# A change to a kernel

A Trainium2 kernel in raw Bass. Each change is traced through the code before it is run; then its result is given, and at the end why.

## The inputs

From the reference program:

~~~python
kernel_name = 'mk_adj_ffn_d1_adj_r2_c8e84a'
_drawn_inputs = setup_inputs
def setup_inputs(seed: int=0):
    np.random.seed(seed)
    _w = jnp.asarray
    def _rec_inputs():
        import jax
        import jax.numpy as jnp
        _gk = jax.random.key(seed)
        x = -0.0002928 + 1 * jax.random.normal(jax.random.fold_in(_gk, 1), (32, 256, 128), jnp.float32)
        _w = (1.0 + jnp.arange(256, dtype=jnp.float32)) ** (-0.5)
        _w = _w / _w.mean()
        _pij = jnp.clip(0.015625 * _w[:, None] * _w[None, :], 0.0, 1.0)
        _a = jax.random.uniform(jax.random.fold_in(_gk, 2), (32, 256, 256)) < _pij
        adj = _a.astype(jnp.int32)
        return (x, adj)
    x, adj = _rec_inputs()
    def _L0_gnn_setup():
        import jax, jax.numpy as jnp
        import numpy as np
        B, N, DIN, DOUT = (16, 512, 128, 128)
        NEG_SLOPE = 0.2
        key = jax.random.key(seed)
        k1, k2, k3, k4 = jax.random.split(key, 4)
        h = jax.random.normal(k1, (B, N, DIN), dtype=jnp.float32)
        adj_mask = jax.random.randint(k2, (B, N, N), 0, 2, dtype=jnp.int32)
        W = jax.random.normal(k3, (DOUT, DIN), dtype=jnp.float32) * (1.0 / np.sqrt(DIN))
        a = jax.random.normal(k4, (2 * DOUT,), dtype=jnp.float32) * (1.0 / np.sqrt(2 * DOUT))
        return {'h': h, 'adj_mask': adj_mask, 'W': W, 'a': a}
    _L0_gnn_all = _L0_gnn_setup()
    _L0_gnn_in = {k: v for k, v in _L0_gnn_all.items() if k in ('W', 'a')}
    del _L0_gnn_all
    def _L0_ffn_setup():
        import jax, jax.numpy as jnp
        import numpy as np
        TOP_K = 2
        LN_EPS = 1e-05
        key = jax.random.key(seed)
        ks = jax.random.split(key, 8)
        B, S, D, E, H = (16, 512, 128, 8, 512)
        x = jax.random.normal(ks[0], (B, S, D), dtype=jnp.float32)
        Wr = jax.random.normal(ks[1], (D, E), dtype=jnp.float32) * 0.1
        br = jnp.zeros((E,), dtype=jnp.float32)
        ln_g = jnp.ones((E, D), dtype=jnp.float32)
        ln_b = jnp.zeros((E, D), dtype=jnp.float32)
        W1 = jax.random.normal(ks[2], (E, D, H), dtype=jnp.float32) * (1.0 / np.sqrt(D))
        b1 = jnp.zeros((E, H), dtype=jnp.float32)
        W2 = jax.random.normal(ks[3], (E, H, D), dtype=jnp.float32) * (1.0 / np.sqrt(H))
        b2 = jnp.zeros((E, D), dtype=jnp.float32)
        return {'x': x, 'Wr': Wr, 'br': br, 'ln_g': ln_g, 'ln_b': ln_b, 'W1': W1, 'b1': b1, 'W2': W2, 'b2': b2}
    _L0_ffn_all = _L0_ffn_setup()
    _L0_ffn_in = {k: v for k, v in _L0_ffn_all.items() if k in ('Wr', 'br', 'ln_g', 'ln_b', 'W1', 'b1', 'W2', 'b2')}
    del _L0_ffn_all
    return {'x': x, 'adj': adj, 'L0_gnn_W': _L0_gnn_in['W'], 'L0_gnn_a': _L0_gnn_in['a'], 'L0_ffn_Wr': _L0_ffn_in['Wr'], 'L0_ffn_br': _L0_ffn_in['br'], 'L0_ffn_ln_g': _L0_ffn_in['ln_g'], 'L0_ffn_ln_b': _L0_ffn_in['ln_b'], 'L0_ffn_W1': _L0_ffn_in['W1'], 'L0_ffn_b1': _L0_ffn_in['b1'], 'L0_ffn_W2': _L0_ffn_in['W2'], 'L0_ffn_b2': _L0_ffn_in['b2']}
def setup_inputs(seed=0):
    import zlib
    import numpy as np
    out = dict(_drawn_inputs(seed))
    spreads = {'L0_ffn_br': (0.0, 0.1),
     'L0_ffn_ln_g': (1.0, 0.2),
     'L0_ffn_ln_b': (0.0, 0.1),
     'L0_ffn_b1': (0.0, 0.1),
     'L0_ffn_b2': (0.0, 0.1)}
    factors = {}
    for name, (base, spread) in spreads.items():
        noise = np.random.default_rng([zlib.crc32(name.encode()), seed]).standard_normal(out[name].shape)
        drawn = base * np.exp(spread * noise) if base else spread * noise
        out[name] = jnp.asarray(drawn.astype(out[name].dtype))
    for name, factor in factors.items():
        out[name] = (out[name] * factor).astype(out[name].dtype)
    return out
~~~

## The kernel

This version passes the check below. Parts that the changes do not touch are left out, as marked.

~~~python
from contextlib import ExitStack
import concourse.bass as bass
from concourse import mybir
F32 = mybir.dt.float32
F32R = mybir.dt.float32r
BF16 = mybir.dt.bfloat16
I32 = mybir.dt.int32
U32 = mybir.dt.uint32
ALU = mybir.AluOpType
ACT = mybir.ActivationFunctionType
AX_X = mybir.AxisListType.X
P = 128
EPS = 1e-5
SLOPE = 0.2
MASKED = -1e36
FLOOR = -1e31
TINY = 1e-30
TOPK = 2
SPILL = 256
class Chain:
    def __init__(self, engine, s, name, n, per_pass):
        self.engine, self.sem, self.name, self.base, self.per_pass, self.k = engine, s[name], name, n * per_pass, per_pass, 0
    def mark(self, ins):
        self.k += 1
        ins.then_inc(self.sem, 1)
    def wait(self):
        self.engine.wait_ge(self.sem, self.base + self.k)
    def waits(self):
        return self.name, self.base + self.k
# ... lines 30 to 33 left out
    def close(self):
        assert self.k == self.per_pass, (self.k, self.per_pass)
# ... lines 36 to 44 left out
            yield from g
class Step:
    def __init__(self, n, slots):
        self.n, self.i, self.u, self.known = n, n // slots, n % slots, True
    @staticmethod
    def of_loop(i, u, slots):
        st = Step(0, slots)
        st.i, st.u, st.known = i + u // slots, u % slots, False
        st.n = slots * i + u
        return st
    def late(self, k):
        return bool(not self.known or self.n >= k)
def gat_moe(nc, x, adj, gat_w, gat_a, wr, br, ln_g, ln_b, w1, b1, w2, b2, out):
    B, N, D = x.shape
    E, _, H = w1.shape
    assert D == P and N == 2 * P and E == 8 and H % P == 0
    HC = H // P
    GS = 2
    TS = GS * N // P
    STEPS = B // GS
    TOK = B * N
    NT = TOK // P
    W = N
    STAGES = 6
    PEELED = 8
    SLOTS2 = 4
    CONSTS = 16
    assert STEPS % 2 == 0 and STEPS > PEELED
    SLOTS = SPILL
    SC = SLOTS // P
    PB = 512 // SLOTS
    TILES = TOK * TOPK // SLOTS + E
    REGION = TOK + SLOTS
    SPARE = E * REGION
    SPARE_ROWS = E * SLOTS
    ROW = D + 4
    DEST, WGT = D, D + 1
    PRODUCTS = ((0, 0), (0, 1), (1, 0))
    ADDS = 16 * SC
    assert TILES % SLOTS2 == 0 and SLOTS2 % 2 == 0
    NP = HC + 3
    WCOLS = H + HC * D
    G_COL, B_COL, B1_COL, B2_COL = 0, 1, 2, 2 + HC
    rows_dram = nc.dram_tensor("rows_by_expert", [SPARE + SPARE_ROWS, ROW], F32, kind="Internal").ap()
    w_dram = nc.dram_tensor("split_weights", [E, P, 2 * WCOLS], F32, kind="Internal").ap()
# ... lines 90 to 93 left out
    with ExitStack() as ctx:
        def sb(name, shape, dt=F32):
            return ctx.enter_context(nc.sbuf_tensor(name, shape, dt))
        def sem(name):
            return ctx.enter_context(nc.semaphore(name))
        bank = [ctx.enter_context(nc.psum_tensor(f"bank{i}", [P, 512], F32)) for i in range(4)]
        pair = ctx.enter_context(nc.psum_tensor("pair", [P, 2, 512], F32))
        hid_a = ctx.enter_context(nc.psum_tensor("hid_a", [P, 2, 512], F32))
# ... lines 102 to 104 left out
        ps_logit = bank[3][:, 0:TS * E].rearrange("p (t e) -> p t e", e=E)
        ps_rank = hid_a[:, 1, 0:TS * E].rearrange("p (t e) -> p t e", e=E)
        ps_count = bank[0][:, 0:E]
        ps_xT = [bank[0], bank[3]]
        ps_hid = [pair, hid_a]
        ps_yT = bank[1]
        ps_y = bank[2]
        ident = sb("ident", [P, P])
        before = sb("before", [P, P], BF16)
        ones_bf = sb("ones_bf", [P, P], BF16)
        count_i = sb("count_i", [P, TILES], I32)
# ... lines 116 to 126 left out
        pcol = sb("pcol", [P, E, NP])
        raw = sb("raw", [P, WCOLS])
# ... lines 129 to 139 left out
        sc = sb("sc", [P, 2, TS, W])
# ... lines 141 to 145 left out
        ex = sb("ex", [P, 2, 2, TS, W])
# ... lines 147 to 149 left out
        PT = sb("PT", [P, GS, 2, W])
# ... lines 151 to 189 left out
        tile_change = sb("tile_change", [1, TILES])
        tile_spare = sb("tile_spare", [1, TILES])
        adds_t = sb("adds_t", [1, TILES])
        plan_added = sb("plan_added", [1, TILES], I32)
        rows = sb("rows", [P, SLOTS2, SC, ROW])
        meta = sb("meta", [P, SLOTS2, SC, 2])
        wexp = sb("wexp", [P, SLOTS2, 2, WCOLS])
        wpar = sb("wpar", [P, SLOTS2, NP])
        goes_to = sb("goes_to", [P, SLOTS2, SC], I32)
        x_split = sb("x_split", [P, 2, 2, SLOTS])
        hid_split = sb("hid_split", [P, 2, 2, HC, SLOTS])
        hid = ex_lo
        yT = sc[:, 0, 0:2]
        xe = sc[:, 0, 2]
        yw = sc[:, 1].rearrange("p t (c d) -> p t c d", c=SC)
        s = {n: sem(n) for n in (
            "small_loaded", "raw_loaded", "w_high_made", "w_split", "w_stored", "spare_filled", "consts", "wT_ready", "wT_copied", "wa_ready", "wa_copied",
# ... lines 207 to 211 left out
            "logits_read", "gap_made", "ew_made", "both_made", "rank_ready", "rank_read", "pos_made", "weights_made",
            "dest_made", "dest_next", "scattered0", "scattered1", "dve_a1", "dve_a2", "dve_b1", "dve_b2", "dve_c1", "dve_c2",
            "count_ready", "shift2_made", "dve_plan", "plan_made", "pads_written",
            "rows_in0", "rows_in1", "rows_in2", "rows_in3", "wexp_in0", "wexp_in1", "wexp_in2", "wexp_in3",
            "meta_made", "var1_made", "var2_made", "rstd1_made", "rstd2_made", "seen_final", "wa2_made", "xT_ready", "xe_made", "x_high_made", "x_split_made", "hid_high_made", "hid_split_made", "hid_ready", "gelu_made",
            "yT_ready", "yT_made", "y_ready", "yw_made", "y_added0", "y_added1", "x1_stored", "spill_zeroed")}
        count_regs = {}
        def wait_apart(engine, *waits):
            counts = []
            for j, (name, v) in enumerate(waits):
                if not isinstance(v, int):
                    key = (engine.engine, j)
                    if key not in count_regs:
                        count_regs[key] = engine.alloc_register(f"count{j}")
                    engine.reg_mov(count_regs[key], v)
                    v = engine.snap(count_regs[key])
                counts.append((name, v))
            engine.wait_ge(s["consts"], CONSTS)
            for name, v in counts:
                engine.wait_ge(s[name], v)
        def walk_part1(engine, run):
            for n in range(PEELED):
                run(*(Step(n - k, 2) if n >= k else None for k in range(STAGES)))
            with engine.Fori(PEELED // 2, STEPS // 2) as i:
                for u in range(2):
                    run(*(Step.of_loop(i, u - k, 2) for k in range(STAGES)))
            for n in range(STEPS, STEPS + STAGES - 1):
                run(*(Step(n - k, 2) if n - k < STEPS else None for k in range(STAGES)))
        def walk_part2(engine, run):
            for n in range(2 * SLOTS2):
                run(*(Step(n - k, SLOTS2) if n >= k else None for k in range(4)))
            with engine.Fori(2, TILES // SLOTS2) as i:
                for u in range(SLOTS2):
                    run(*(Step.of_loop(i, u - k, SLOTS2) for k in range(4)))
            for n in range(TILES, TILES + 3):
                run(*(Step(n - k, SLOTS2) if n - k < TILES else None for k in range(4)))
        block = ctx.enter_context(nc.Block())
        @block.sync
        def _(sp):
# ... lines 251 to 301 left out
            def load_tile(r):
                at = sp.value_load(plan_row[0:1, bass.ds(r.n, 1)], min_val=0, max_val=SPARE + SPARE_ROWS - SLOTS)
                ex = sp.value_load(plan_e[0:1, bass.ds(r.n, 1)], min_val=0, max_val=E - 1)
                if r.late(SLOTS2):
                    sp.wait_ge(s["meta_made"], r.n - (SLOTS2 - 1))
                    sp.wait_ge(s["xT_ready"], r.n - (SLOTS2 - 1))
                sp.dma_start(rows[:, r.u], rows_dram[bass.ds(at, SLOTS), :].rearrange("(p c) r -> p c r", c=SC))\
                  .then_inc(s[f"rows_in{r.u}"], 16)
                if r.late(SLOTS2):
                    wait_apart(sp, ("yT_made", r.n - (SLOTS2 - 1)))
                cond = None
                if r.late(SLOTS2):
                    cond = sp.value_load(plan_reload[0:1, bass.ds(r.n, 1)], min_val=0, max_val=1)
                sp.dma_start(wexp[:, r.u].rearrange("p h c -> p (h c)"),
                             w_dram[bass.ds(ex, 1)].rearrange("a p c -> p (a c)"), cond=cond)\
                  .then_inc(s[f"wexp_in{r.u}"], 16)
                sp.dma_start(wpar[:, r.u, :], pcol[:, bass.ds(ex, 1), :].rearrange("p a c -> p (a c)"))\
                  .then_inc(s[f"wexp_in{r.u}"], 16)
            for n in range(SLOTS2):
                load_tile(Step(n, SLOTS2))
            with sp.Fori(1, TILES // SLOTS2) as i:
                for u in range(SLOTS2):
                    load_tile(Step.of_loop(i, u, SLOTS2))
            for q in range(2):
                sp.wait_ge(s[f"y_added{q}"], ADDS * (TILES // 2))
        @block.gpsimd
        def _(pool):
            done = 0
            def built(ins):
                nonlocal done
                done += 1
                ins.then_inc(s["consts"], 1)
                pool.wait_ge(s["consts"], done)
# ... lines 335 to 342 left out
            built(pool.tensor_scalar(region0[:, :], iota_e[:, :], float(REGION), None, ALU.mult))
            built(pool.iota(count_i[:, 0:TILES], pattern=[[1, TILES]], base=0, channel_multiplier=0))
            built(pool.tensor_copy(iota_t[:, :], count_i[0:1, 0:TILES]))
            built(pool.iota(count_i[:, 0:TILES], pattern=[[ADDS, TILES // 2], [0, 2]], base=0, channel_multiplier=0))
            built(pool.tensor_copy(adds_t[:, :], count_i[0:1, 0:TILES]))
            built(pool.iota(count_i[:, 0:TS * TOPK], pattern=[[P, TS], [0, TOPK]], base=0, channel_multiplier=1))
            built(pool.tensor_copy(dest[:, :, :], count_i[:, 0:TS * TOPK].rearrange("p (t k) -> p t k", k=TOPK)))
# ... lines 350 to 359 left out
                pool.tensor_tensor(rstd1[:, st.u], var1[:, st.u], nhalf[:, 0], ALU.pow).then_inc(s["rstd1_made"], 1)
# ... lines 361 to 379 left out
            def run(z, a, b, c, d, e):
                if e:
                    send(e, range(1, TS))
                if z:
                    root1(z)
                if d:
                    address(d)
                if b:
                    root2(b)
                if d:
                    wait_apart(pool, ("xn_copied", d.n + 1), ("pos_made", d.n + 1), ("weights_made", d.n + 1))
                    send(d, range(1))
            walk_part1(pool, run)
            pool.wait_ge(s["plan_made"], 1)
            pool.wait_ge(s["x1_stored"], 16 * STEPS)
            pool.wait_ge(s["spill_zeroed"], 16)
            def send_y(r):
                waits = [("yw_made", r.n + 1)]
                if r.late(2):
                    waits.append((f"y_added{r.u % 2}", ADDS * (SLOTS2 // 2 * r.i + r.u // 2)))
                before_this = f"y_added{(r.u + 1) % 2}"
                if r.late(3):
                    waits.append((before_this, pool.value_load(plan_added[0:1, bass.ds(r.n - 1, 1)],
                                                               min_val=0, max_val=ADDS * TILES)))
                elif r.late(1):
                    waits.append((before_this, ADDS))
                wait_apart(pool, *waits)
                for c in range(SC):
                    pool.indirect_dma_start(
                        out=out[:, :],
                        out_offset=bass.IndirectOffsetOnAxis(ap=goes_to[:, r.u, c:c + 1], axis=0),
                        in_=yw[:, r.u, c, :], in_offset=None, compute_op=ALU.add).then_inc(s[f"y_added{r.u % 2}"], 16)
            walk_part2(pool, lambda r0, r1, r2, r3: r3 and send_y(r3))
        @block.scalar
        def _(act):
            act.wait_ge(s["wT_ready"], 1)
            act.copy(wcat[:, 0:D], ps_hnT[:, 0:D]).then_inc(s["wT_copied"], 1)
            def split_high(e):
                act.wait_ge(s["raw_loaded"], 32 * (e + 1))
                if e > 0:
                    act.wait_ge(s["w_stored"], 16 * e)
                act.copy(wexp[:, e % SLOTS2, 0].bitcast(F32R), raw[:, :]).then_inc(s["w_high_made"], 1)
            def exps(a, tiles):
                for t in tiles:
                    act.activation(ex_hi[:, a.u, t], sc[:, a.u, t], ACT.Exp, bias=bias_hi[:, a.u, t:t + 1])
# ... lines 425 to 488 left out
            walk_part1(act, run)
            def gelu(r, half):
                if half == 0:
                    act.wait_ge(s[f"wexp_in{r.u}"], 32 * (r.i + 1))
                    if r.late(2):
                        act.wait_ge(s["hid_split_made"], 2 * (r.n - 1))
                act.wait_ge(s["hid_ready"], HC // PB * r.n + half + 1)
                for c in range(half * PB, half * PB + PB):
                    last = act.activation(hid[:, r.u % 2, c], ps_hid[r.u % 2][:, c // PB, bass.ts(c % PB, SLOTS)],
                                          ACT.Gelu, bias=wpar[:, r.u, B1_COL + c:B1_COL + c + 1])
                last.then_inc(s["gelu_made"], 1)
            def run(r0, r1, r2, r3):
                if r1:
                    gelu(r1, 0)
                if r0:
                    act.wait_ge(s["xe_made"], r0.n + 1)
                    if r0.late(2):
                        act.wait_ge(s["hid_ready"], HC // PB * (r0.n - 1))
                    act.copy(x_split[:, r0.u % 2, 0].bitcast(F32R), xe).then_inc(s["x_high_made"], 1)
                if r1:
                    gelu(r1, 1)
                    if r1.late(2):
                        act.wait_ge(s["yT_ready"], r1.n - 1)
                    for half in range(2):
                        act.wait_ge(s["gelu_made"], 2 * r1.n + half + 1)
                        act.copy(hid_split[:, r1.u % 2, 0, half * PB:half * PB + PB].bitcast(F32R),
                                 hid[:, r1.u % 2, half * PB:half * PB + PB]).then_inc(s["hid_high_made"], 1)
            walk_part2(act, run)
        @block.tensor
        def _(pe):
# ... lines 519 to 547 left out
                last.then_inc(s[f"pT{g}_ready"], 1)
            def run(z, a, b, c, d, e):
                if a:
                    pe.wait_ge(s["hn_made"], a.n + 1)
                    if a.late(1):
                        pe.wait_ge(s["hnT_copied"], a.n)
                    for t in range(TS):
                        last = pe.transpose(ps_hnT[:, bass.ts(t, P)], hn[:, t], ident[:, :])
                    last.then_inc(s["hnT_ready"], 1)
                if b:
                    transpose_P(b, 0)
                if a:
                    pe.wait_ge(s["hnT_copied"], a.n + 1)
                    if a.late(1):
                        pe.wait_ge(s["scores_made"], a.n)
                    pe.matmul(ps_ej[:, :], wa2_rep[:, :], hnT[:, :], start=True, stop=True).then_inc(s["ej_ready"], 1)
                    if a.late(1):
                        pe.wait_ge(s["wh_copied"], a.n)
                    for t in range(TS):
                        last = pe.matmul(ps_Wh[:, t // 2, t % 2], hnT[:, bass.ts(t, P)], wcat[:, :],
                                         start=True, stop=True)
                    last.then_inc(s["wh_ready"], 1)
                if b:
                    transpose_P(b, 1)
                if c:
                    pe.wait_ge(s["xt_made"], c.n + 1)
                    if c.late(1):
                        pe.wait_ge(s["logits_read"], c.n)
                    for t in range(TS):
                        last = pe.transpose(ps_xtT[:, bass.ts(t, P)], xt[:, t], ident[:, :])
                    last.then_inc(s["xtT_ready"], 1)
                if b:
                    pe.wait_ge(s["pT0_copied"], b.n + 1)
                    pe.wait_ge(s["pT1_copied"], b.n + 1)
                    pe.wait_ge(s["wh_copied"], b.n + 1)
                    if b.late(1):
                        pe.wait_ge(s["x1_made"], b.n)
                    for t in range(TS):
                        for jc in range(2):
                            last = pe.matmul(ps_O[:, bass.ts(t, P)], PT[:, t // 2, jc, bass.ts(t % 2, P)],
                                             Wh[:, b.u, 2 * (t // 2) + jc, 0:D], start=(jc == 0), stop=(jc == 1))
                    last.then_inc(s["O_ready"], 1)
                if d:
                    rank(d)
                if c:
                    pe.wait_ge(s["xtT_copied"], c.n + 1)
                    for t in range(TS):
                        last = pe.matmul(ps_logit[:, t], xtT[:, bass.ts(t, P)], wr_sb[:, :], start=True, stop=True)
                    last.then_inc(s["logits_ready"], 1)
            walk_part1(pe, run)
            pe.wait_ge(s["seen_final"], 1)
            pe.matmul(ps_count, ones_bf[:, :], seen_bf[:, 0], start=True, stop=True).then_inc(s["count_ready"], 1)
            def run(r0, r1, r2, r3):
                if r0:
                    pe.wait_ge(s[f"rows_in{r0.u}"], 16 * (r0.i + 1))
                    if r0.late(2):
                        pe.wait_ge(s["xe_made"], r0.n - 1)
                    for c in range(SC):
                        last = pe.transpose(ps_xT[r0.u % 2][:, bass.ts(c, P)],
                                            rows[:, r0.u, c, 0:D], ident[:, :])
                    last.then_inc(s["xT_ready"], 1)
                if r1:
                    pe.wait_ge(s["x_split_made"], r1.n + 1)
                    pe.wait_ge(s[f"wexp_in{r1.u}"], 32 * (r1.i + 1))
                    if r1.late(2):
                        pe.wait_ge(s["gelu_made"], HC // PB * (r1.n - 1))
                    for c in range(HC):
                        for wpart, xpart in PRODUCTS:
                            last = pe.matmul(ps_hid[r1.u % 2][:, c // PB, bass.ts(c % PB, SLOTS)],
                                             wexp[:, r1.u, wpart, bass.ts(c, P)].bitcast(F32R),
                                             x_split[:, r1.u % 2, xpart].bitcast(F32R),
                                             start=((wpart, xpart) == PRODUCTS[0]), stop=((wpart, xpart) == PRODUCTS[-1]))
                        if c % PB == PB - 1:
                            last.then_inc(s["hid_ready"], 1)
                if r3:
                    pe.wait_ge(s["yT_made"], r3.n + 1)
                    if r3.late(1):
                        pe.wait_ge(s["yw_made"], r3.n)
                    for c in range(SC):
                        last = pe.transpose(ps_y[:, bass.ts(c, P)],
                                            yT[:, r3.u % 2, bass.ts(c, P)], ident[:, :])
                    last.then_inc(s["y_ready"], 1)
                if r2:
                    if r2.late(1):
                        pe.wait_ge(s["yT_made"], r2.n)
                    for c in range(HC):
                        if c % PB == 0:
                            pe.wait_ge(s["hid_split_made"], HC // PB * r2.n + c // PB + 1)
                        for wpart, hpart in PRODUCTS:
                            last = pe.matmul(ps_yT[:, 0:SLOTS],
                                             wexp[:, r2.u, wpart, H + c * D:H + (c + 1) * D].bitcast(F32R),
                                             hid_split[:, r2.u % 2, hpart, c].bitcast(F32R),
                                             start=(c == 0 and (wpart, hpart) == PRODUCTS[0]),
                                             stop=(c == HC - 1 and (wpart, hpart) == PRODUCTS[-1]))
                    last.then_inc(s["yT_ready"], 1)
            walk_part2(pe, run)
        @block.vector
        def _(dve):
# ... lines 646 to 649 left out
            dve.tensor_copy(wa2[:, :], ps_ej[:, 1:2]).then_inc(s["wa2_made"], 1)
            dve.wait_ge(s["wa2_made"], 1)
            dve.tensor_copy(wa2_rep[:, :], wa2[:, :].to_broadcast([P, P])).then_inc(s["wa_copied"], 1)
            dve.wait_ge(s["prow_T"], 1)
            dve.tensor_copy(pcol[:, :, :],
                            ps_O[:, 0:NP * E].rearrange("p (c e) -> p e c", e=E)).then_inc(s["prow_copied"], 1)
            def mask(a):
                wait_apart(dve, (f"adj_loaded{a.u}", 16 * (a.i + 1)),
                           *[("scores_made", a.n - 1)] * a.late(2))
                dve.tensor_scalar(mneg[:, a.u], adj_sb[:, a.u], 0, MASKED, ALU.is_equal, ALU.mult)\
                   .then_inc(s["mneg_made"], 1)
                yield
# ... lines 662 to 672 left out
                dve.tensor_scalar(var1[:, a.u], mv1[:, a.u, :, 1], EPS, None, ALU.add).then_inc(s["var1_made"], 1)
# ... lines 674 to 805 left out
            def run(z, a, b, c, d, e):
                weave(a and norm_in(a))
                if c:
                    shift_out(c)
                weave(one_by_one(b and soften(b), z and variance_in(z), z and mask(z), a and scores(a)),
                      d and choose(d))
                weave(b and residual(b), d and place(d))
                if z and z.known and z.n < E:
                    dve.wait_ge(s["w_high_made"], z.n + 1)
                    dve.tensor_tensor(wexp[:, z.n % SLOTS2, 1].bitcast(F32R), raw[:, :], wexp[:, z.n % SLOTS2, 0],
                                      ALU.subtract).then_inc(s["w_split"], 1)
            walk_part1(dve, run)
            dve.tensor_copy(seen_bf[:, 0], seen[:, :]).then_inc(s["seen_final"], 1)
            dve.wait_ge(s["count_ready"], 1)
            ch = Chain(dve, s, "dve_plan", 0, 14)
            def seq(ch, ins):
                ch.mark(ins)
                ch.wait()
# ... lines 824 to 842 left out
            seq(ch, dve.tensor_scalar(tile_spare[:, :], tile_e[:, :], float(E), None, ALU.is_ge))
            seq(ch, dve.tensor_tensor(tile_change[:, 0:TILES - 1], tile_change[:, 0:TILES - 1],
                                      tile_spare[:, 1:TILES], ALU.max))
            dve.scalar_tensor_tensor(out=plan_added[:, 0:TILES - 1], in0=tile_change[:, 0:TILES - 1],
                                     scalar=float(ADDS), in1=adds_t[:, 0:TILES - 1], op0=ALU.mult, op1=ALU.add)
            ch.close()
            dve.tensor_scalar(plan_e[:, :], tile_e[:, :], float(E - 1), None, ALU.min)
            dve.tensor_tensor(plan_reload[:, SLOTS2:TILES], tile_e[:, SLOTS2:TILES], tile_e[:, 0:TILES - SLOTS2],
# ... lines 851 to 853 left out
            def run(r0, r1, r2, r3):
                if r3:
                    dve.wait_ge(s["yT_ready"], r3.n + 1)
                    if r3.late(2):
                        dve.wait_ge(s["y_ready"], r3.n - 1)
                    dve.tensor_scalar(yT[:, r3.u % 2], ps_yT[:, 0:SLOTS],
                                      wpar[:, r3.u, B2_COL:B2_COL + 1], None, ALU.add).then_inc(s["yT_made"], 1)
                if r0:
                    dve.wait_ge(s["xT_ready"], r0.n + 1)
                    dve.wait_ge(s[f"wexp_in{r0.u}"], 32 * (r0.i + 1))
                    if r0.late(1):
                        dve.wait_ge(s["x_split_made"], r0.n)
                    dve.tensor_scalar(xe, ps_xT[r0.u % 2][:, 0:SLOTS],
                                      wpar[:, r0.u, G_COL:G_COL + 1], wpar[:, r0.u, B_COL:B_COL + 1],
                                      ALU.mult, ALU.add).then_inc(s["xe_made"], 1)
                if r2:
                    if r2.late(2):
                        dve.wait_ge(s["yT_ready"], r2.n - 1)
                    for half in range(2):
                        chunks = slice(half * PB, half * PB + PB)
                        dve.wait_ge(s["hid_high_made"], 2 * r2.n + half + 1)
                        dve.tensor_tensor(hid_split[:, r2.u % 2, 1, chunks].bitcast(F32R), hid[:, r2.u % 2, chunks],
                                          hid_split[:, r2.u % 2, 0, chunks], ALU.subtract)\
                           .then_inc(s["hid_split_made"], 1)
                if r0:
                    dve.wait_ge(s["x_high_made"], r0.n + 1)
                    dve.tensor_tensor(x_split[:, r0.u % 2, 1].bitcast(F32R), xe, x_split[:, r0.u % 2, 0],
                                      ALU.subtract).then_inc(s["x_split_made"], 1)
                    dve.wait_ge(s[f"rows_in{r0.u}"], 16 * (r0.i + 1))
                    if r0.late(SLOTS2):
                        dve.wait_ge(s["yw_made"], r0.n - (SLOTS2 - 1))
                    dve.tensor_copy(meta[:, r0.u], rows[:, r0.u, :, DEST:WGT + 1]).then_inc(s["meta_made"], 1)
                if r3:
                    dve.wait_ge(s["y_ready"], r3.n + 1)
                    dve.wait_ge(s["meta_made"], r3.n + 1)
                    if r3.late(SLOTS2):
                        dve.wait_ge(s[f"y_added{r3.u % 2}"], ADDS * (SLOTS2 // 2 * (r3.i - 1) + r3.u // 2 + 1))
                    dve.tensor_copy(goes_to[:, r3.u], meta[:, r3.u, :, 0].bitcast(I32))
                    for c in range(SC):
                        last = dve.tensor_scalar(yw[:, r3.u, c],
                                                 ps_y[:, bass.ts(c, P)],
                                                 meta[:, r3.u, c, 1:2], None, ALU.mult)
                    last.then_inc(s["yw_made"], 1)
            walk_part2(dve, run)
    return nc
_INS = ["x", "adj", "L0_gnn_W", "L0_gnn_a", "L0_ffn_Wr", "L0_ffn_br", "L0_ffn_ln_g", "L0_ffn_ln_b",
        "L0_ffn_W1", "L0_ffn_b1", "L0_ffn_W2", "L0_ffn_b2"]
def kernel(**inputs):
# ... lines 902 to 907 left out
    for name in _INS:
        a = _np.ascontiguousarray(inputs[name])
        arrays[f"in_{name}_dram"] = a
        args.append(nc.dram_tensor(f"in_{name}_dram", a.shape, _mybir.dt.from_np(a.dtype), kind="ExternalInput").ap())
    tokens, width = inputs["x"].shape[0] * inputs["x"].shape[1], inputs["x"].shape[2]
    args.append(nc.dram_tensor("out_0_dram", (tokens + SPILL, width), _mybir.dt.float32, kind="ExternalOutput").ap())
# ... lines 914 to 917 left out
~~~

## The check

Each version is built for the chip and then run in the instruction-level simulator with its race detector on. The run must end, and the outputs must be finite and agree with the reference within bounds. A version can fail by a data race, a semaphore race, a deadlock, NaN or inf, wrong values, a read of memory that it has not written, or a refusal by the build. The simulator fills memory that was never written with NaN and refuses most reads of bytes that still belong to an earlier tile.

## Change 1, to the kernel above

~~~diff
--- before.py
+++ after.py
@@ -45,13 +45,17 @@
             yield from g
 class Step:
     def __init__(self, n, slots):
-        self.n, self.i, self.u, self.known = n, n // slots, n % slots, True
+        self.n, self.i, self.u, self.known, self.slots = n, n // slots, n % slots, True, slots
     @staticmethod
     def of_loop(i, u, slots):
         st = Step(0, slots)
         st.i, st.u, st.known = i + u // slots, u % slots, False
         st.n = slots * i + u
         return st
+    def slot(self, k):
+        return self.u % k
+    def turn(self, k):
+        return self.n // k if self.known else self.i * (self.slots // k) + self.u // k
     def late(self, k):
         return bool(not self.known or self.n >= k)
 def gat_moe(nc, x, adj, gat_w, gat_a, wr, br, ln_g, ln_b, w1, b1, w2, b2, out):
@@ -67,7 +71,8 @@
     W = N
     STAGES = 6
     PEELED = 8
-    SLOTS2 = 4
+    SLOTS2 = 3
+    UNROLL2 = 6
     CONSTS = 16
     assert STEPS % 2 == 0 and STEPS > PEELED
     SLOTS = SPILL
@@ -81,7 +86,7 @@
     DEST, WGT = D, D + 1
     PRODUCTS = ((0, 0), (0, 1), (1, 0))
     ADDS = 16 * SC
-    assert TILES % SLOTS2 == 0 and SLOTS2 % 2 == 0
+    assert TILES % UNROLL2 == 0 and UNROLL2 % SLOTS2 == 0 and UNROLL2 % 2 == 0
     NP = HC + 3
     WCOLS = H + HC * D
     G_COL, B_COL, B1_COL, B2_COL = 0, 1, 2, 2 + HC
@@ -105,6 +110,7 @@
         ps_logit = bank[3][:, 0:TS * E].rearrange("p (t e) -> p t e", e=E)
         ps_rank = hid_a[:, 1, 0:TS * E].rearrange("p (t e) -> p t e", e=E)
         ps_count = bank[0][:, 0:E]
+        ps_bfold = bank[0][:, 0:HC]
         ps_xT = [bank[0], bank[3]]
         ps_hid = [pair, hid_a]
         ps_yT = bank[1]
@@ -200,7 +206,6 @@
         hid_split = sb("hid_split", [P, 2, 2, HC, SLOTS])
         hid = ex_lo
         yT = sc[:, 0, 0:2]
-        xe = sc[:, 0, 2]
         yw = sc[:, 1].rearrange("p t (c d) -> p t c d", c=SC)
         s = {n: sem(n) for n in (
             "small_loaded", "raw_loaded", "w_high_made", "w_split", "w_stored", "spare_filled", "consts", "wT_ready", "wT_copied", "wa_ready", "wa_copied",
@@ -212,9 +217,9 @@
             "logits_read", "gap_made", "ew_made", "both_made", "rank_ready", "rank_read", "pos_made", "weights_made",
             "dest_made", "dest_next", "scattered0", "scattered1", "dve_a1", "dve_a2", "dve_b1", "dve_b2", "dve_c1", "dve_c2",
             "count_ready", "shift2_made", "dve_plan", "plan_made", "pads_written",
-            "rows_in0", "rows_in1", "rows_in2", "rows_in3", "wexp_in0", "wexp_in1", "wexp_in2", "wexp_in3",
-            "meta_made", "var1_made", "var2_made", "rstd1_made", "rstd2_made", "seen_final", "wa2_made", "xT_ready", "xe_made", "x_high_made", "x_split_made", "hid_high_made", "hid_split_made", "hid_ready", "gelu_made",
-            "yT_ready", "yT_made", "y_ready", "yw_made", "y_added0", "y_added1", "x1_stored", "spill_zeroed")}
+            "rows_in0", "rows_in1", "rows_in2", "wexp_in0", "wexp_in1", "wexp_in2",
+            "meta_made", "var1_made", "var2_made", "rstd1_made", "rstd2_made", "seen_final", "wa2_made", "xT_ready", "x_high_made", "x_split_made", "hid_high_made", "hid_split_made", "hid_ready", "gelu_made",
+            "yT_ready", "yT_made", "y_ready", "yw_made", "y_added0", "y_added1", "y_added2", "bfold_ready", "bfold_read", "x1_stored", "spill_zeroed")}
         count_regs = {}
         def wait_apart(engine, *waits):
             counts = []
@@ -238,13 +243,13 @@
             for n in range(STEPS, STEPS + STAGES - 1):
                 run(*(Step(n - k, 2) if n - k < STEPS else None for k in range(STAGES)))
         def walk_part2(engine, run):
-            for n in range(2 * SLOTS2):
-                run(*(Step(n - k, SLOTS2) if n >= k else None for k in range(4)))
-            with engine.Fori(2, TILES // SLOTS2) as i:
-                for u in range(SLOTS2):
-                    run(*(Step.of_loop(i, u - k, SLOTS2) for k in range(4)))
+            for n in range(UNROLL2):
+                run(*(Step(n - k, UNROLL2) if n >= k else None for k in range(4)))
+            with engine.Fori(1, TILES // UNROLL2) as i:
+                for u in range(UNROLL2):
+                    run(*(Step.of_loop(i, u - k, UNROLL2) for k in range(4)))
             for n in range(TILES, TILES + 3):
-                run(*(Step(n - k, SLOTS2) if n - k < TILES else None for k in range(4)))
+                run(*(Step(n - k, UNROLL2) if n - k < TILES else None for k in range(4)))
         block = ctx.enter_context(nc.Block())
         @block.sync
         def _(sp):
@@ -305,25 +310,25 @@
                 if r.late(SLOTS2):
                     sp.wait_ge(s["meta_made"], r.n - (SLOTS2 - 1))
                     sp.wait_ge(s["xT_ready"], r.n - (SLOTS2 - 1))
-                sp.dma_start(rows[:, r.u], rows_dram[bass.ds(at, SLOTS), :].rearrange("(p c) r -> p c r", c=SC))\
-                  .then_inc(s[f"rows_in{r.u}"], 16)
+                sp.dma_start(rows[:, r.slot(SLOTS2)], rows_dram[bass.ds(at, SLOTS), :].rearrange("(p c) r -> p c r", c=SC))\
+                  .then_inc(s[f"rows_in{r.slot(SLOTS2)}"], 16)
                 if r.late(SLOTS2):
                     wait_apart(sp, ("yT_made", r.n - (SLOTS2 - 1)))
                 cond = None
                 if r.late(SLOTS2):
                     cond = sp.value_load(plan_reload[0:1, bass.ds(r.n, 1)], min_val=0, max_val=1)
-                sp.dma_start(wexp[:, r.u].rearrange("p h c -> p (h c)"),
+                sp.dma_start(wexp[:, r.slot(SLOTS2)].rearrange("p h c -> p (h c)"),
                              w_dram[bass.ds(ex, 1)].rearrange("a p c -> p (a c)"), cond=cond)\
-                  .then_inc(s[f"wexp_in{r.u}"], 16)
-                sp.dma_start(wpar[:, r.u, :], pcol[:, bass.ds(ex, 1), :].rearrange("p a c -> p (a c)"))\
-                  .then_inc(s[f"wexp_in{r.u}"], 16)
-            for n in range(SLOTS2):
-                load_tile(Step(n, SLOTS2))
-            with sp.Fori(1, TILES // SLOTS2) as i:
-                for u in range(SLOTS2):
-                    load_tile(Step.of_loop(i, u, SLOTS2))
-            for q in range(2):
-                sp.wait_ge(s[f"y_added{q}"], ADDS * (TILES // 2))
+                  .then_inc(s[f"wexp_in{r.slot(SLOTS2)}"], 16)
+                sp.dma_start(wpar[:, r.slot(SLOTS2), :], pcol[:, bass.ds(ex, 1), :].rearrange("p a c -> p (a c)"))\
+                  .then_inc(s[f"wexp_in{r.slot(SLOTS2)}"], 16)
+            for n in range(UNROLL2):
+                load_tile(Step(n, UNROLL2))
+            with sp.Fori(1, TILES // UNROLL2) as i:
+                for u in range(UNROLL2):
+                    load_tile(Step.of_loop(i, u, UNROLL2))
+            for q in range(SLOTS2):
+                sp.wait_ge(s[f"y_added{q}"], ADDS * (TILES // SLOTS2))
         @block.gpsimd
         def _(pool):
             done = 0
@@ -343,7 +348,7 @@
             built(pool.tensor_scalar(region0[:, :], iota_e[:, :], float(REGION), None, ALU.mult))
             built(pool.iota(count_i[:, 0:TILES], pattern=[[1, TILES]], base=0, channel_multiplier=0))
             built(pool.tensor_copy(iota_t[:, :], count_i[0:1, 0:TILES]))
-            built(pool.iota(count_i[:, 0:TILES], pattern=[[ADDS, TILES // 2], [0, 2]], base=0, channel_multiplier=0))
+            built(pool.iota(count_i[:, 0:TILES], pattern=[[ADDS, TILES // SLOTS2], [0, SLOTS2]], base=0, channel_multiplier=0))
             built(pool.tensor_copy(adds_t[:, :], count_i[0:1, 0:TILES]))
             built(pool.iota(count_i[:, 0:TS * TOPK], pattern=[[P, TS], [0, TOPK]], base=0, channel_multiplier=1))
             built(pool.tensor_copy(dest[:, :, :], count_i[:, 0:TS * TOPK].rearrange("p (t k) -> p t k", k=TOPK)))
@@ -396,9 +401,13 @@
             def send_y(r):
                 waits = [("yw_made", r.n + 1)]
                 if r.late(2):
-                    waits.append((f"y_added{r.u % 2}", ADDS * (SLOTS2 // 2 * r.i + r.u // 2)))
-                before_this = f"y_added{(r.u + 1) % 2}"
-                if r.late(3):
+                    if r.known:
+                        back = Step(r.n - 2, UNROLL2)
+                    else:
+                        back = Step.of_loop(r.i, r.u - 2, UNROLL2)
+                    waits.append((f"y_added{back.slot(SLOTS2)}", ADDS * (back.turn(SLOTS2) + 1)))
+                before_this = f"y_added{(r.u - 1) % SLOTS2}"
+                if r.late(4):
                     waits.append((before_this, pool.value_load(plan_added[0:1, bass.ds(r.n - 1, 1)],
                                                                min_val=0, max_val=ADDS * TILES)))
                 elif r.late(1):
@@ -407,8 +416,8 @@
                 for c in range(SC):
                     pool.indirect_dma_start(
                         out=out[:, :],
-                        out_offset=bass.IndirectOffsetOnAxis(ap=goes_to[:, r.u, c:c + 1], axis=0),
-                        in_=yw[:, r.u, c, :], in_offset=None, compute_op=ALU.add).then_inc(s[f"y_added{r.u % 2}"], 16)
+                        out_offset=bass.IndirectOffsetOnAxis(ap=goes_to[:, r.slot(SLOTS2), c:c + 1], axis=0),
+                        in_=yw[:, r.slot(SLOTS2), c, :], in_offset=None, compute_op=ALU.add).then_inc(s[f"y_added{r.slot(SLOTS2)}"], 16)
             walk_part2(pool, lambda r0, r1, r2, r3: r3 and send_y(r3))
         @block.scalar
         def _(act):
@@ -418,7 +427,9 @@
                 act.wait_ge(s["raw_loaded"], 32 * (e + 1))
                 if e > 0:
                     act.wait_ge(s["w_stored"], 16 * e)
-                act.copy(wexp[:, e % SLOTS2, 0].bitcast(F32R), raw[:, :]).then_inc(s["w_high_made"], 1)
+                act.activation(wexp[:, e % SLOTS2, 0, 0:H].bitcast(F32R), raw[:, 0:H], ACT.Identity,
+                               scale=pcol[:, e, G_COL:G_COL + 1])
+                act.copy(wexp[:, e % SLOTS2, 0, H:WCOLS].bitcast(F32R), raw[:, H:WCOLS]).then_inc(s["w_high_made"], 1)
             def exps(a, tiles):
                 for t in tiles:
                     act.activation(ex_hi[:, a.u, t], sc[:, a.u, t], ACT.Exp, bias=bias_hi[:, a.u, t:t + 1])
@@ -489,23 +500,23 @@
             walk_part1(act, run)
             def gelu(r, half):
                 if half == 0:
-                    act.wait_ge(s[f"wexp_in{r.u}"], 32 * (r.i + 1))
+                    act.wait_ge(s[f"wexp_in{r.slot(SLOTS2)}"], 32 * (r.turn(SLOTS2) + 1))
                     if r.late(2):
                         act.wait_ge(s["hid_split_made"], 2 * (r.n - 1))
                 act.wait_ge(s["hid_ready"], HC // PB * r.n + half + 1)
                 for c in range(half * PB, half * PB + PB):
                     last = act.activation(hid[:, r.u % 2, c], ps_hid[r.u % 2][:, c // PB, bass.ts(c % PB, SLOTS)],
-                                          ACT.Gelu, bias=wpar[:, r.u, B1_COL + c:B1_COL + c + 1])
+                                          ACT.Gelu, bias=wpar[:, r.slot(SLOTS2), B1_COL + c:B1_COL + c + 1])
                 last.then_inc(s["gelu_made"], 1)
             def run(r0, r1, r2, r3):
+                if r0:
+                    act.wait_ge(s["xT_ready"], r0.n + 1)
+                    if r0.late(2):
+                        act.wait_ge(s["hid_ready"], HC // PB * (r0.n - 1))
+                    act.copy(x_split[:, r0.u % 2, 0].bitcast(F32R), ps_xT[r0.u % 2][:, 0:SLOTS])\
+                       .then_inc(s["x_high_made"], 1)
                 if r1:
                     gelu(r1, 0)
-                if r0:
-                    act.wait_ge(s["xe_made"], r0.n + 1)
-                    if r0.late(2):
-                        act.wait_ge(s["hid_ready"], HC // PB * (r0.n - 1))
-                    act.copy(x_split[:, r0.u % 2, 0].bitcast(F32R), xe).then_inc(s["x_high_made"], 1)
-                if r1:
                     gelu(r1, 1)
                     if r1.late(2):
                         act.wait_ge(s["yT_ready"], r1.n - 1)
@@ -548,6 +559,8 @@
                 last.then_inc(s[f"pT{g}_ready"], 1)
             def run(z, a, b, c, d, e):
                 if a:
+                    if z and z.known:
+                        pe.wait_ge(s["bfold_read"], min(z.n, E))
                     pe.wait_ge(s["hn_made"], a.n + 1)
                     if a.late(1):
                         pe.wait_ge(s["hnT_copied"], a.n)
@@ -594,27 +607,36 @@
                     for t in range(TS):
                         last = pe.matmul(ps_logit[:, t], xtT[:, bass.ts(t, P)], wr_sb[:, :], start=True, stop=True)
                     last.then_inc(s["logits_ready"], 1)
+                if z and z.known and z.n < E:
+                    pe.wait_ge(s["raw_loaded"], 32 * (z.n + 1))
+                    if a:
+                        pe.wait_ge(s["hnT_copied"], a.n + 1)
+                    pe.matmul(ps_bfold, ident[:, :], pcol[:, z.n, B1_COL:B1_COL + HC], start=True, stop=False)
+                    for c in range(HC):
+                        last = pe.matmul(ps_bfold[:, c:c + 1], raw[:, bass.ts(c, P)], pcol[:, z.n, B_COL:B_COL + 1],
+                                         start=False, stop=(c == HC - 1))
+                    last.then_inc(s["bfold_ready"], 1)
             walk_part1(pe, run)
             pe.wait_ge(s["seen_final"], 1)
             pe.matmul(ps_count, ones_bf[:, :], seen_bf[:, 0], start=True, stop=True).then_inc(s["count_ready"], 1)
             def run(r0, r1, r2, r3):
                 if r0:
-                    pe.wait_ge(s[f"rows_in{r0.u}"], 16 * (r0.i + 1))
+                    pe.wait_ge(s[f"rows_in{r0.slot(SLOTS2)}"], 16 * (r0.turn(SLOTS2) + 1))
                     if r0.late(2):
-                        pe.wait_ge(s["xe_made"], r0.n - 1)
+                        pe.wait_ge(s["x_split_made"], r0.n - 1)
                     for c in range(SC):
                         last = pe.transpose(ps_xT[r0.u % 2][:, bass.ts(c, P)],
-                                            rows[:, r0.u, c, 0:D], ident[:, :])
+                                            rows[:, r0.slot(SLOTS2), c, 0:D], ident[:, :])
                     last.then_inc(s["xT_ready"], 1)
                 if r1:
                     pe.wait_ge(s["x_split_made"], r1.n + 1)
-                    pe.wait_ge(s[f"wexp_in{r1.u}"], 32 * (r1.i + 1))
+                    pe.wait_ge(s[f"wexp_in{r1.slot(SLOTS2)}"], 32 * (r1.turn(SLOTS2) + 1))
                     if r1.late(2):
                         pe.wait_ge(s["gelu_made"], HC // PB * (r1.n - 1))
                     for c in range(HC):
                         for wpart, xpart in PRODUCTS:
                             last = pe.matmul(ps_hid[r1.u % 2][:, c // PB, bass.ts(c % PB, SLOTS)],
-                                             wexp[:, r1.u, wpart, bass.ts(c, P)].bitcast(F32R),
+                                             wexp[:, r1.slot(SLOTS2), wpart, bass.ts(c, P)].bitcast(F32R),
                                              x_split[:, r1.u % 2, xpart].bitcast(F32R),
                                              start=((wpart, xpart) == PRODUCTS[0]), stop=((wpart, xpart) == PRODUCTS[-1]))
                         if c % PB == PB - 1:
@@ -635,7 +657,7 @@
                             pe.wait_ge(s["hid_split_made"], HC // PB * r2.n + c // PB + 1)
                         for wpart, hpart in PRODUCTS:
                             last = pe.matmul(ps_yT[:, 0:SLOTS],
-                                             wexp[:, r2.u, wpart, H + c * D:H + (c + 1) * D].bitcast(F32R),
+                                             wexp[:, r2.slot(SLOTS2), wpart, H + c * D:H + (c + 1) * D].bitcast(F32R),
                                              hid_split[:, r2.u % 2, hpart, c].bitcast(F32R),
                                              start=(c == 0 and (wpart, hpart) == PRODUCTS[0]),
                                              stop=(c == HC - 1 and (wpart, hpart) == PRODUCTS[-1]))
@@ -653,6 +675,15 @@
             dve.wait_ge(s["prow_T"], 1)
             dve.tensor_copy(pcol[:, :, :],
                             ps_O[:, 0:NP * E].rearrange("p (c e) -> p e c", e=E)).then_inc(s["prow_copied"], 1)
+            def split_low(e):
+                dve.wait_ge(s["bfold_ready"], e + 1)
+                dve.tensor_copy(pcol[:, e, B1_COL:B1_COL + HC], ps_bfold).then_inc(s["bfold_read"], 1)
+                dve.wait_ge(s["w_high_made"], e + 1)
+                high, low = wexp[:, e % SLOTS2, 0], wexp[:, e % SLOTS2, 1].bitcast(F32R)
+                dve.scalar_tensor_tensor(out=low[:, 0:H], in0=raw[:, 0:H], scalar=pcol[:, e, G_COL:G_COL + 1],
+                                         in1=high[:, 0:H], op0=ALU.mult, op1=ALU.subtract)
+                dve.tensor_tensor(low[:, H:WCOLS], raw[:, H:WCOLS], high[:, H:WCOLS], ALU.subtract)\
+                   .then_inc(s["w_split"], 1)
             def mask(a):
                 wait_apart(dve, (f"adj_loaded{a.u}", 16 * (a.i + 1)),
                            *[("scores_made", a.n - 1)] * a.late(2))
@@ -811,13 +842,11 @@
                       d and choose(d))
                 weave(b and residual(b), d and place(d))
                 if z and z.known and z.n < E:
-                    dve.wait_ge(s["w_high_made"], z.n + 1)
-                    dve.tensor_tensor(wexp[:, z.n % SLOTS2, 1].bitcast(F32R), raw[:, :], wexp[:, z.n % SLOTS2, 0],
-                                      ALU.subtract).then_inc(s["w_split"], 1)
+                    split_low(z.n)
             walk_part1(dve, run)
             dve.tensor_copy(seen_bf[:, 0], seen[:, :]).then_inc(s["seen_final"], 1)
             dve.wait_ge(s["count_ready"], 1)
-            ch = Chain(dve, s, "dve_plan", 0, 14)
+            ch = Chain(dve, s, "dve_plan", 0, 15)
             def seq(ch, ins):
                 ch.mark(ins)
                 ch.wait()
@@ -843,8 +872,10 @@
             seq(ch, dve.tensor_scalar(tile_spare[:, :], tile_e[:, :], float(E), None, ALU.is_ge))
             seq(ch, dve.tensor_tensor(tile_change[:, 0:TILES - 1], tile_change[:, 0:TILES - 1],
                                       tile_spare[:, 1:TILES], ALU.max))
-            dve.scalar_tensor_tensor(out=plan_added[:, 0:TILES - 1], in0=tile_change[:, 0:TILES - 1],
-                                     scalar=float(ADDS), in1=adds_t[:, 0:TILES - 1], op0=ALU.mult, op1=ALU.add)
+            seq(ch, dve.scalar_tensor_tensor(out=tile_change[:, 0:TILES - 1], in0=tile_change[:, 0:TILES - 1],
+                                             scalar=float(ADDS), in1=adds_t[:, 0:TILES - 1],
+                                             op0=ALU.mult, op1=ALU.add))
+            dve.tensor_scalar(plan_added[:, 0:TILES - 1], tile_change[:, 0:TILES - 1], float(ADDS), None, ALU.max)
             ch.close()
             dve.tensor_scalar(plan_e[:, :], tile_e[:, :], float(E - 1), None, ALU.min)
             dve.tensor_tensor(plan_reload[:, SLOTS2:TILES], tile_e[:, SLOTS2:TILES], tile_e[:, 0:TILES - SLOTS2],
@@ -857,15 +888,7 @@
                     if r3.late(2):
                         dve.wait_ge(s["y_ready"], r3.n - 1)
                     dve.tensor_scalar(yT[:, r3.u % 2], ps_yT[:, 0:SLOTS],
-                                      wpar[:, r3.u, B2_COL:B2_COL + 1], None, ALU.add).then_inc(s["yT_made"], 1)
-                if r0:
-                    dve.wait_ge(s["xT_ready"], r0.n + 1)
-                    dve.wait_ge(s[f"wexp_in{r0.u}"], 32 * (r0.i + 1))
-                    if r0.late(1):
-                        dve.wait_ge(s["x_split_made"], r0.n)
-                    dve.tensor_scalar(xe, ps_xT[r0.u % 2][:, 0:SLOTS],
-                                      wpar[:, r0.u, G_COL:G_COL + 1], wpar[:, r0.u, B_COL:B_COL + 1],
-                                      ALU.mult, ALU.add).then_inc(s["xe_made"], 1)
+                                      wpar[:, r3.slot(SLOTS2), B2_COL:B2_COL + 1], None, ALU.add).then_inc(s["yT_made"], 1)
                 if r2:
                     if r2.late(2):
                         dve.wait_ge(s["yT_ready"], r2.n - 1)
@@ -877,22 +900,22 @@
                            .then_inc(s["hid_split_made"], 1)
                 if r0:
                     dve.wait_ge(s["x_high_made"], r0.n + 1)
-                    dve.tensor_tensor(x_split[:, r0.u % 2, 1].bitcast(F32R), xe, x_split[:, r0.u % 2, 0],
-                                      ALU.subtract).then_inc(s["x_split_made"], 1)
-                    dve.wait_ge(s[f"rows_in{r0.u}"], 16 * (r0.i + 1))
+                    dve.tensor_tensor(x_split[:, r0.u % 2, 1].bitcast(F32R), ps_xT[r0.u % 2][:, 0:SLOTS],
+                                      x_split[:, r0.u % 2, 0], ALU.subtract).then_inc(s["x_split_made"], 1)
+                    dve.wait_ge(s[f"rows_in{r0.slot(SLOTS2)}"], 16 * (r0.turn(SLOTS2) + 1))
                     if r0.late(SLOTS2):
                         dve.wait_ge(s["yw_made"], r0.n - (SLOTS2 - 1))
-                    dve.tensor_copy(meta[:, r0.u], rows[:, r0.u, :, DEST:WGT + 1]).then_inc(s["meta_made"], 1)
+                    dve.tensor_copy(meta[:, r0.slot(SLOTS2)], rows[:, r0.slot(SLOTS2), :, DEST:WGT + 1]).then_inc(s["meta_made"], 1)
                 if r3:
                     dve.wait_ge(s["y_ready"], r3.n + 1)
                     dve.wait_ge(s["meta_made"], r3.n + 1)
                     if r3.late(SLOTS2):
-                        dve.wait_ge(s[f"y_added{r3.u % 2}"], ADDS * (SLOTS2 // 2 * (r3.i - 1) + r3.u // 2 + 1))
-                    dve.tensor_copy(goes_to[:, r3.u], meta[:, r3.u, :, 0].bitcast(I32))
+                        dve.wait_ge(s[f"y_added{r3.slot(SLOTS2)}"], ADDS * r3.turn(SLOTS2))
+                    dve.tensor_copy(goes_to[:, r3.slot(SLOTS2)], meta[:, r3.slot(SLOTS2), :, 0].bitcast(I32))
                     for c in range(SC):
-                        last = dve.tensor_scalar(yw[:, r3.u, c],
+                        last = dve.tensor_scalar(yw[:, r3.slot(SLOTS2), c],
                                                  ps_y[:, bass.ts(c, P)],
-                                                 meta[:, r3.u, c, 1:2], None, ALU.mult)
+                                                 meta[:, r3.slot(SLOTS2), c, 1:2], None, ALU.mult)
                     last.then_inc(s["yw_made"], 1)
             walk_part2(dve, run)
     return nc
~~~

### Trace

1. The hunks, in the diff's order.
   - `Step` gains `slots`, `slot(k)` and `turn(k)`.
   - `SLOTS2` goes from 4 to 3, and `UNROLL2 = 6` is new, with a new assert.
   - `ps_bfold` is `bank[0][:, 0:HC]`. `xe` goes. Semaphores: `rows_in3`, `wexp_in3`, `xe_made` go; `y_added2`, `bfold_ready`, `bfold_read` come.
   - `walk_part2` peels 6 steps, then loops by 6.
   - SP: `rows`, `wexp`, `wpar` go by `slot(3)`, and three `y_added` are waited for at the end.
   - Pool: `adds_t` steps every 3 tiles; `send_y` waits on tiles n-2 and n-1.
   - ACT: `split_high` scales W1 by `pcol` G; part 2 copies x straight from `ps_xT`.
   - PE: a `bfold_read` wait, the bias-fold matmuls, and new slot indices.
   - DVE: `split_low`; a plan chain of 15; the `xe` block removed; `meta`, `goes_to`, `yw` by `slot(3)`.

2. Counts. `TOK` = 32*256 = 8192, so `TILES` = 8192*2/256 + 8 = 72. 72 % 6 = 0, 6 % 3 = 0 and 6 % 2 = 0, so the assert holds. The loop `Fori(1, 12)` covers n = 6..71 and the tail covers 72..74. For `of_loop(i, -1, 6)`: i-1, u = 5, n = 6i-1, slot 2, turn 2(i-1)+1. At i = 1 that is n = 5, and 5//3 = 1 agrees. Parity `u % 2` is also the parity of n.

3. Does the fold compute the right bias? `raw[:, bass.ts(c, P)]` is W1's chunk with D on partitions, so each one-column matmul adds W1^T·ln_b to column c. The identity matmul with `start=True` covers all HC columns first. The Trainium skill's PSUM page says a matmul without the first flag adds where the bit is set, so the four additions land on b1. Scaling `raw[:, 0:H]` by G and subtracting `high` gives the matching low part. The values agree.

4. Is bank 0 safe in part 1? In peeled step n, the hnT transposes wait `bfold_read >= min(z.n, E)`, which is n, and folds 0..n-1 have been issued by then. In loop step n = 8, `z.known` is False, so fold 7 is not waited for by that line. `hn_made >= 8` remains. Its producer is in left-out lines, as is the bank of `ps_hnT`; nothing printed convicts it.

5. Who writes `pcol` before the new ACT and PE reads? DVE does, with `prow_copied`. The printed lines of `split_high` and of the fold wait for `raw_loaded` only. Lines 425 to 488 and 519 to 547 are left out, and any wait there is unknown. This stays an open possibility of a race.

6. `raw` has a new reader, PE. `split_low` waits `bfold_ready >= e+1` before the instruction that increments `w_split`, so a reload keyed on `w_split` would also follow PE. The fold for e needs PE's step e to finish, and DVE's earlier work of step e precedes `split_low` in its program. No cycle shows here in the printed lines.

7. Plan chain: one more `seq` makes 15, and the constant is 15. `adds_t[t]` = ADDS*(t//3), and a change adds ADDS, giving tile t's own completion on slot t%3. For t = 2 without a change the value 0 becomes ADDS by `ALU.max`, which only waits longer. `tile_change` as both `out` and `in0` is elementwise over the same range, and `seq` waits before `plan_added` reads it. This closes.

8. `send_y`: for n = 2, back = 0, `y_added0 >= ADDS*1`; before_this is `y_added1 >= ADDS`. For n = 3, the first loop trip (r3 = 6-3), back = 1, turn 0, `y_added1 >= ADDS`; before_this is `y_added2`, value `plan_added[2]`. Tile 4 uses slot 1 again only after tile 3 has waited on tile 1. These counts fit.

9. x path. ACT copies `ps_xT` after `xT_ready`, and DVE reads the same bank only after `x_high_made`, so the two reads of one bank are ordered. PE's rewrite two tiles later waits `x_split_made >= n-1`, that is, tile n-2's DVE read. The removed `xe` wait on `wexp_in` guarded `wpar` G and B, which this block no longer reads.

10. Slot reuse on SP for tile n: `meta_made >= n-2` and `xT_ready >= n-2` mean tile n-3 is done with `rows`. `yT_made >= n-2` means tile n-3 is done with `wexp` and `wpar`. Both name the right tile.

11. DVE part 2 by hand. `run(r0, r1, r2, r3)` gets tiles n, n-1, n-2, n-3. The printed order is r3's `yT`, r2's low half, r0's x split and `meta`, and then r3's `yw`. The r0 part holds `if r0.late(SLOTS2): dve.wait_ge(s["yw_made"], r0.n - (SLOTS2 - 1))`.
    - n = 0..2: `late(3)` is False and there is no r3; `meta` slots 0, 1, 2 are written.
    - n = 3: r0 = tile 3, r3 = tile 0. `late(3)` is True, so the wait is `yw_made >= 3 - 2 = 1`.

12. Which instruction gives the first `yw_made`? `last.then_inc(s["yw_made"], 1)` is in the second `if r3:` block, after the r0 block, on the same DVE stream in the same call. In steps 0..2 r3 is None, so the count is still 0. The printed users of `yw_made` on Pool and PE only wait.

13. Could the wait be met at four slots? There n = 4 waited `yw_made >= 4 - 3 = 1`, and tile 0's `yw` was written in the call for n = 3. With three slots the tile that must be finished is n-3, exactly the tile whose `yw` comes later in this call. DVE therefore stands at tile 3's `meta` and never reaches tile 0's `yw`.

14. The rest follows. Pool's tile 0 waits `yw_made >= 1`; SP's later tiles wait for `yT_made` to grow; the final `y_added` waits are never met. A middle trip, n = 30, would wait `yw_made >= 28`, tile 27, again r3 of that call, so the fault is in every trip.

15. Weighing: the `pcol` reads and the n = 8 use of bank 0 depend on left-out lines and are only possible. DVE's wait on an increment that comes later in its own stream holds on every schedule. The forecast is a hang at part 2's fourth step.

Verdict before the run: it deadlocks (chance of passing: 3 in 100).

### Result

The version failed with a data race.

~~~text
RaceCondition: Single-core race (core 0)
READ(pcol) without proper synchronization with prior op WRITE(pcol) which is DVE instruction #4, but this READ is only synchronized with DVE instructions through #0.
Prior Instruction I-3968 : DVE TensorCopy wait:S[prow_T]>=1 out=[dt.float32@pcol_set:[[56, 128], [1, 56]]] in=[dt.float32@bank2_set:[[512, 128], [1, 8], [8, 7]]]  update:S[prow_copied]++1
Current Instruction I-1869 : ACT Activation wait:S[raw_loaded]>=32 out=[dt.float32r@wexp_set:[[6144, 128], [1, 512]]] in=[dt.float32@raw_set:[[1024, 128], [1, 512]], 0, dt.float32@pcol_set:[[56, 128], [1, 1]], 0] func=ActivationFunctionType.Identity 
~~~

## Trying a fix

Step 5 names this fault: DVE's `prow_copied` copy writes `pcol`, while ACT's `Identity` waits only `raw_loaded>=32`, reaching DVE #0, not #4. ACT and PE's fold need `prow_copied`. The deadlock of steps 11 to 13 would follow, so `meta` moves behind `yw`.

~~~diff
--- before.py
+++ after.py
@@ -425,4 +425,5 @@
             act.copy(wcat[:, 0:D], ps_hnT[:, 0:D]).then_inc(s["wT_copied"], 1)
             def split_high(e):
+                act.wait_ge(s["prow_copied"], 1)
                 act.wait_ge(s["raw_loaded"], 32 * (e + 1))
                 if e > 0:
@@ -609,4 +610,5 @@
                     last.then_inc(s["logits_ready"], 1)
                 if z and z.known and z.n < E:
+                    pe.wait_ge(s["prow_copied"], 1)
                     pe.wait_ge(s["raw_loaded"], 32 * (z.n + 1))
                     if a:
@@ -903,8 +905,4 @@
                     dve.tensor_tensor(x_split[:, r0.u % 2, 1].bitcast(F32R), ps_xT[r0.u % 2][:, 0:SLOTS],
                                       x_split[:, r0.u % 2, 0], ALU.subtract).then_inc(s["x_split_made"], 1)
-                    dve.wait_ge(s[f"rows_in{r0.slot(SLOTS2)}"], 16 * (r0.turn(SLOTS2) + 1))
-                    if r0.late(SLOTS2):
-                        dve.wait_ge(s["yw_made"], r0.n - (SLOTS2 - 1))
-                    dve.tensor_copy(meta[:, r0.slot(SLOTS2)], rows[:, r0.slot(SLOTS2), :, DEST:WGT + 1]).then_inc(s["meta_made"], 1)
                 if r3:
                     dve.wait_ge(s["y_ready"], r3.n + 1)
@@ -918,4 +916,9 @@
                                                  meta[:, r3.slot(SLOTS2), c, 1:2], None, ALU.mult)
                     last.then_inc(s["yw_made"], 1)
+                if r0:
+                    dve.wait_ge(s[f"rows_in{r0.slot(SLOTS2)}"], 16 * (r0.turn(SLOTS2) + 1))
+                    if r0.late(SLOTS2):
+                        dve.wait_ge(s["yw_made"], r0.n - (SLOTS2 - 1))
+                    dve.tensor_copy(meta[:, r0.slot(SLOTS2)], rows[:, r0.slot(SLOTS2), :, DEST:WGT + 1]).then_inc(s["meta_made"], 1)
             walk_part2(dve, run)
     return nc
~~~

Both `pcol` readers now follow DVE's copy, and `split_low` inherits that order through them. In part 2 the call for n first finishes tile n-3's `goes_to` and `yw`, so `yw_made >= n-2` is met before `meta` reuses the slot. SP's load of tile n needs `meta` of tile n-3, made three calls earlier, so no cycle appears. The remaining risks are left-out users of bank 0 or `raw`, and the fold's accumulation group; they look moderate. Chance of passing: 72 in 100.

The patched version passed the check.

The run confirms the patched version as a whole; it was not run on a chip. The patch cures the race. No hunk ran alone, so neither the PE wait nor the hang's cure is proven separately. "ACT and PE's fold need `prow_copied`" guesses at left-out lines for PE: the message names only ACT, and PE may already be ordered. What is given up is `meta`, and so SP's reload of `rows`, running ahead of `yw`.

## Why change 1 failed

The rule is in the Trainium skill's architecture page: engines run in parallel and synchronize only through semaphores. At e = 0, `raw_loaded` counts weight loads and says nothing about `pcol`. In the passing kernel `split_high` read only `raw`, so its waits covered its inputs. A chip has the same hazard: an early ACT read would scale W1's high part by bytes that are not yet ln_g. How often the timing would allow that is not run.

The trace in hindsight. Step 5 reached the missing order, but left it open on account of left-out lines, and step 15 ranked it below the hang. Step 5's "`raw_loaded` only" is too narrow: `split_high` also waits `w_stored` for e > 0, and the fold also waits `hnT_copied` when `a` is present; neither wait applies at e = 0, where the race is reported.

Two printed facts separate ACT from PE. PE later writes `ps_O`, which the `pcol` copy reads, so PE already had cause to wait for that copy before that write; whether an unseen line does so before fold 0 is not printed. ACT has no printed part 1 use of `pcol` before the change, and the diff adds no wait with the new read.

Step 15 also assumed that the surest fault is met first: this read is in part 1, while the hang is at part 2's fourth step. Steps 11 to 14 hold by recount, but the hang itself was not run. In the patched version the `meta` block follows `last.then_inc(s["yw_made"], 1)`, and tile 0's `meta_made` comes from the call for n = 0.

To carry over. When a change gives an engine its first read of a buffer, look for a wait on that engine that reaches the write of that buffer, either on the producer's own semaphore or through a later event that is ordered after the write. A wait on the other operand's load covers a compute engine's write to that buffer only if that load is itself ordered after the write. Of two faults, the one that the run reaches first decides the reported failure, even if the other is more certain from the printed lines.
